# A change to a kernel

A Trainium2 kernel in raw Bass. Each change is traced through the code before it is run; then its result is given, and at the end why.

## The inputs

From the reference program:

~~~python
kernel_name = 'mk_conv_attn_hybrid_d2_conv_nhwc384_r4_77bb5d'
~~~

The reference program's inputs, by name, type and shape:

~~~text
x: float32 [8, 32, 32, 96]
L0_conv_Wg: float32 [96, 8]
L0_conv_bg: float32 [8]
L0_conv_W1: float32 [8, 96, 384]
L0_conv_b1: float32 [8, 384]
L0_conv_W2: float32 [8, 384, 96]
L0_conv_b2: float32 [8, 96]
L1_attn_w_attn: float32 [288, 96]
L1_attn_b_attn: float32 [288]
L1_attn_w_proj: float32 [96, 96]
L1_attn_b_proj: float32 [96]
L1_ffn_gate_w: float32 [96, 4]
L1_ffn_gate_b: float32 [4]
L1_ffn_w1: float32 [4, 96, 384]
L1_ffn_b1: float32 [4, 384]
L1_ffn_w2: float32 [4, 384, 96]
L1_ffn_b2: float32 [4, 96]
~~~

## The kernel

This version passes the check below. Parts that the changes do not touch are left out, as marked.

~~~python
from collections import namedtuple
from contextlib import ExitStack
import concourse.bass as bass
from concourse import mybir
F32 = mybir.dt.float32
F16 = mybir.dt.float16
BF16 = mybir.dt.bfloat16
I32 = mybir.dt.int32
U32 = mybir.dt.uint32
ALU = mybir.AluOpType
ACT = mybir.ActivationFunctionType
AX = mybir.AxisListType.X
P = 128
NIMG, T, D = 8, 1024, 96
TT = T // P
CH = 512
NC = T // CH
TC = CH // P
HID = 384
HT = HID // P
EA, EC = 8, 4
NE = EA + EC
TOP = 2
H, HD = 6, 16
TR = 3
ONE = D
B2 = ONE + 1
# ... lines 28 to 30 left out
NEG = -1.0e30
NBLK = (TOP * T + EA * (P - 1)) // P
QUADS = [range(n, min(n + TC, NBLK)) for n in range(0, NBLK, TC)]
GA, GC = len(QUADS), NC * EC
RING = 16
W1_COLS = 2 * HID
W2_COLS = HT * 2 * D
W_COLS = W1_COLS + W2_COLS
XBUFS = 4
YBUFS = 3
MAX_UNITS = [(h, i, part) for h in range(H) for i in range(TT) for part in range(1 if i < TC else 2)]
SOFT_STEPS = [(t, c, j) for t in range(2) for c in range(NC) for j in range(TC * (c + 1))]
# ... lines 43 to 45 left out
W_PARTS = NE // 2
ZEROS = 8
# ... lines 48 to 51 left out
def wait(eng, sem, value):
    if value > 0:
        eng.wait_ge(sem, value)
# ... lines 55 to 57 left out
SHARED = {"x_turn": 1, "gn_mean": 1, "gn_spread": 1, "logits_a": 1, "rank": 1, "xs_turn": 1, "x1_turn": 1, "qk": 1,
          "val": 1, "maxima": 1, "project": 1, "x2_turn": 1, "logits_c": 1, "turn_watt": 1, "turn_wp": 1}
Group = namedtuple("Group", "moe b n c e")
Step = namedtuple("Step", "phase slot up down j")
# ... lines 62 to 65 left out
def steps(it):
    for n in range(GA + 1):
        up = group_a(it, n) if n < GA else None
        down = group_a(it, n - 1) if n else group_c(it - 3, GC - 1)
        for j in range(TC):
            yield Step("a", TC * n + j, up, down, j)
    for n in range(STEPS + 2):
        yield Step("s", n, None, None, n)
    for n in range(GC):
        up = group_c(it - 2, n)
        down = group_c(it - 2, n - 1) if n else None
        for j in range(TC):
            yield Step("c", TC * n + j, up, down, j)
def maxima_at(first, last, n0, n1, off):
    return [(slot, "max", n0 + k, off) for slot, ks in spread(n1 - n0, range(first, last + 1)).items() for k in ks]
MAX_C = 26
def sorted_in(slots, off):
    return [(slot, "xs_turn", q, off) for q, slot in enumerate(slots)]
def fetches(slots):
    return [(slot, "prefetch", n, 1) for n, slot in enumerate(slots)]
NORM = [(15, "x_turn", 0, 1), (17, "x_turn", 1, 1), (18, "gn_stats", 0, 1), (20, "gn_mean", 0, 1),
        (22, "gn_spread", 0, 1), (24, "gn_apply", 0, 1), (26, "logits_a", 0, 1), (27, "route_a", 0, 1)]
ROUTE = [(0, "route_a", 1, 1), (0, "route_a", 2, 1), (2, "rank", 0, 1), (2, "exp_a", 0, 1)]
IN_A = [(4, "store", 0, -3), (8, "x_load", 0, 1), (1, "ln2", 0, -2), (3, "ln2", 1, -2),
        (5, "ln2_apply", 0, -2), (6, "ln2_apply", 1, -2), (9, "x2_turn", 0, -2), (11, "x2_turn", 1, -2),
        (13, "logits_c", 0, -2), *maxima_at(0, 24, MAX_C, MAXU, -1), (25, "maxima", 0, -1), *NORM]
IN_S = [(0, "exp_c", 0, -2), *ROUTE, (2, "gather", 0, 0), (2, "gather", 1, 0),
        (5, "route_c", 0, -2), (6, "route_c", 1, -2), (7, "route_c", 2, -2), (8, "route_c", 3, -2),
        (10, "merge", 0, 0), (11, "ln1", 0, 0), (11, "scatter", 0, 1), (11, "scatter", 1, 1), (13, "ln1_apply", 0, 0),
        (16, "merge", 1, 0), (16, "gate_a", 0, 1), (17, "ln1", 1, 0), (17, "scatter", 2, 1), (17, "scatter", 3, 1),
# ... lines 96 to 102 stand in the diff
    at = {}
    for slot, chore, unit, off in items:
        at.setdefault(slot, []).append((chore, unit, off))
    return at
# ... lines 107 to 124 stand in the diff
                (7, "x1_turn", 0, -1), (9, "x1_turn", 1, -1), (11, "qk", 0, -1), (12, "qk", 1, -1), (13, "qk", 2, -1),
                (14, "qk", 3, -1), (16, "val", 0, -1), (18, "val", 1, -1), *NORM,
                *maxima_at(20, 27, 0, MAXU, -1), (27, "maxima", 0, -1)]
    return {"a": placed(in_a), "s": placed(in_s), "c": placed(in_c)}
def chores(table, it, step):
    for name, unit, off in table[step.phase].get(step.slot, ()):
        if off is None:
            yield name, unit, 0
        elif 0 <= it + off < NIMG:
            yield name, unit, it + off
def run_chores(m, chore, some):
    for name, unit, b in some:
        before = m.k
        chore(name, unit, b)
        m.k = before + SHARED.get(name, 0)
def attended(it, phase):
    return min(max(it - 1 if phase == "a" else it, 0), NIMG)
def build(nc, x, cWg, cbg, cW1, cb1, cW2, cb2, w_attn, b_attn, w_proj, b_proj,
          fWg, fbg, fW1, fb1, fW2, fb2, out):
    nc.disable_value_cache = True
    with ExitStack() as ctx:
        def sb(name, shape, dt=F32):
            return ctx.enter_context(nc.sbuf_tensor(name, shape, dt))
        def sem(name):
            return ctx.enter_context(nc.semaphore(name))
        wring = sb("wring", [P, RING, W_COLS], F16)
        w1c = sb("w1c", [B2 + 2, EC, W1_COLS], F16)
        w2c = sb("w2c", [P, EC, HT, 2, D], F16)
        select = sb("select", [B2 + 2, P], F16)
        wga = sb("wga", [ONE + 1, EA])
        wgc = sb("wgc", [ONE + 1, EC])
        wgh = sb("wgh", [ONE + 1, EC], F16)
        wgl = sb("wgl", [ONE + 1, EC], F16)
        wqh = sb("wqh", [ONE + 1, 3 * D], F16)
        wql = sb("wql", [ONE + 1, 3 * D], F16)
        wp = sb("wp", [D, 2, D])
        ident = sb("ident", [P, P])
        identb = sb("identb", [P, P], BF16)
        mask_q = sb("mask_q", [P, P], BF16)
        mask_k = sb("mask_k", [P, P], BF16)
        before = sb("before", [P, P], BF16)
        onesb = sb("onesb", [P, P], BF16)
        group = sb("group", [D, D])
# ... lines 168 to 176 stand in the diff
        gmv = sb("gmv", [D, 2])
        gmean = sb("gmean", [D, 1])
        gdev = sb("gdev", [D, 1])
        gspread = sb("gspread", [D, 1])
        gvar = sb("gvar", [D, 1])
        grstd = sb("grstd", [D, 1])
        gshift = sb("gshift", [D, 1])
        xsf = sb("xsf", [D, 2, CH])
        xsh = sb("xsh", [ONE + 1, NBLK * P], F16)
        xsl = sb("xsl", [ONE + 1, NBLK * P], F16)
        hid = sb("hid", [P, HT, CH])
        hidh = sb("hidh", [P, 2, HT, CH], F16)
        hidl = sb("hidl", [P, 2, HT, CH], F16)
        ysort = sb("ysort", [P, YBUFS, TC, D])
# ... lines 191 to 194 left out
        maskb = sb("maskb", [P, TT + 1, EA], BF16)
# ... lines 196 to 198 left out
        gate_a = sb("gate_a", [P, TOP, TT])
# ... lines 200 to 208 left out
        past = sb("past", [1, NBLK, EA])
        expf = sb("expf", [1, NBLK])
        expert_of = sb("expert_of", [1, 2, NBLK], I32)
# ... lines 212 to 214 left out
        prob_c = sb("prob_c", [P, TT, 8])
# ... lines 216 to 228 left out
        xbh = sb("xbh", [ONE + 1, T], F16)
        xbl = sb("xbl", [ONE + 1, T], F16)
        mpart = sb("mpart", [P, H, TT, 2])
        mneg = sb("mneg", [P, P])
# ... lines 233 to 237 left out
        xch = sb("xch", [ONE + 1, T], F16)
        xcl = sb("xcl", [ONE + 1, T], F16)
        with nc.sbuf_tensor("ygot", [P, TOP, TT, D], F32) as ygot:
            pass
        xs = sb("xs", [P, NBLK, D])
        with nc.sbuf_tensor("qk_hl", [D, 2, 2, T], F16) as qk_hl:
            pass
        rb = sb("rb", [D, 2, T])
        with nc.sbuf_tensor("w1_raw", [B2 + 1, NE, HID], F32) as w1_raw, \
                nc.sbuf_tensor("w2_raw", [P, NE, HT, D], F32) as w2_raw, \
                nc.sbuf_tensor("watt", [D, 3, D], F32) as watt, \
                nc.sbuf_tensor("batt", [ONE + 1, 3 * D], F32) as batt, \
                nc.sbuf_tensor("wpad", [D, 2, TR, 32], F32) as wpad:
# ... lines 251 to 255 left out
        wq_dram = nc.dram_tensor("wq_dram", (EA, P, W_COLS), F16, kind="Internal").ap()
        xs_dram = [nc.dram_tensor(f"xs_dram{i}", (NBLK * P, D), F32, kind="Internal").ap() for i in range(2)]
        y_dram = [nc.dram_tensor(f"y_dram{i}", (NBLK * P, D), F32, kind="Internal").ap() for i in range(2)]
        qk_dram = nc.dram_tensor("qk_dram", (2, 2, D, T), F16, kind="Internal").ap()
        rsum_dram = nc.dram_tensor("rsum_dram", (H, T), F32, kind="Internal").ap()
        ps_u = [ctx.enter_context(nc.psum_tensor(f"ps_u{i}", [P, CH], F32)) for i in range(2)]
        ps_y = [ctx.enter_context(nc.psum_tensor(f"ps_y{i}", [P, CH], F32)) for i in range(2)]
        ps_r = [ctx.enter_context(nc.psum_tensor(f"ps_r{i}", [P, CH], F32)) for i in range(3)]
        ps_m = ctx.enter_context(nc.psum_tensor("ps_m", [P, CH], F32))
        soft_banks = ps_r + ps_u
        def soft_bank(k):
            return soft_banks[k % len(soft_banks)]
        def ring(b, blk):
            n = b * NBLK + blk
            return n % RING, n // RING
        wg_loaded = sem("wg_loaded")
        w1_loaded = [sem(f"w1_loaded{i}") for i in range(W_PARTS)]
# ... lines 273 to 279 stand in the diff
        m_full, m_free = sem("m_full"), sem("m_free")
        up_full, h_ready, hl_ready = sem("up_full"), sem("h_ready"), sem("hl_ready")
        y_full = sem("y_full")
        y_free = [sem("y_free_a"), sem("y_free_c")]
        y_sorted = sem("y_sorted")
        y_out = [sem(f"y_out{i}") for i in range(YBUFS)]
        gathered = [sem(f"gathered{i}") for i in range(NC)]
        mx_full, mx_free = sem("mx_full"), sem("mx_free")
        s_full, p_ready = sem("s_full"), sem("p_ready")
        pv_step, pv_free = sem("pv_step"), sem("pv_free")
        x_loaded, xt_ready = sem("x_loaded"), sem("xt_ready")
        gn_in, gn_ready = sem("gn_in"), sem("gn_ready")
        gn_var, gn_rstd = sem("gn_var"), sem("gn_rstd")
        ln1_var, ln1_rstd = sem("ln1_var"), sem("ln1_rstd")
        ln2_var, ln2_rstd = sem("ln2_var"), sem("ln2_rstd")
        margin_ready, odds_ready, mask_ready, slots_ready = (sem("margin_ready"), sem("odds_ready"),
                                                             sem("mask_ready"), sem("slots_ready"))
        scattered, xs_in, xsf_ready, xs_ready = sem("scattered"), sem("xs_in"), sem("xsf_ready"), sem("xs_ready")
        merged = sem("merged")
        xn1_ready, xn2_ready, xb_ready, xc_ready = (sem("xn1_ready"), sem("xn2_ready"), sem("xb_ready"),
                                                    sem("xc_ready"))
        shift_ready, ex_ready = sem("shift_ready"), sem("ex_ready")
        hi_ready = sem("hi_ready")
        qk_split, qk_out, qk_stacked, v_ready = sem("qk_split"), sem("qk_out"), sem("qk_stacked"), sem("v_ready")
        mneg_ready, m_split, m_stacked = sem("mneg_ready"), sem("m_split"), sem("m_stacked")
        yt_ready, sums_in, rsum_ready = sem("yt_ready"), sem("sums_in"), sem("rsum_ready")
        rsum_out, rb_in, yn_ready = sem("rsum_out"), sem("rb_in"), sem("yn_ready")
        xo_ready, out_done = sem("xo_ready"), sem("out_done")
        QK_DMAS = 2 * 3
        PER_HALF = TOP * TC
# ... lines 310 to 313 left out
        def _(sp):
            grp = Count()
            def load_w1(part):
                e = 2 * part
                w, b1, b2, e0 = (cW1, cb1, cb2, e) if e < EA else (fW1, fb1, fb2, e - EA)
                sp.dma_start(w1_raw[0:D, e:e + 2, :], w[e0:e0 + 2].rearrange("e d f -> d e f")
                             ).then_inc(w1_loaded[part], 16)
                sp.dma_start(w1_raw[ONE:ONE + 1, e:e + 2, :], b1[e0:e0 + 2].rearrange("(a e) f -> a e f", a=1)
                             ).then_inc(w1_loaded[part], 16)
                sp.dma_start(w1_raw[B2:B2 + 1, e:e + 2, 0:D], b2[e0:e0 + 2].rearrange("(a e) f -> a e f", a=1)
                             ).then_inc(w1_loaded[part], 16)
            def load_w2(part):
                e = 2 * part
                w, e0 = (cW2, e) if e < EA else (fW2, e - EA)
                sp.dma_start(w2_raw[:, e:e + 2, :, :], w[e0:e0 + 2].rearrange("e (j p) o -> p e j o", p=P)
                             ).then_inc(w2_loaded[part], 16)
            sp.dma_start(wga[0:D, :], cWg).then_inc(wg_loaded, 16)
            sp.dma_start(wga[D:D + 1, :], cbg.rearrange("(a e) -> a e", a=1)).then_inc(wg_loaded, 16)
            sp.dma_start(wgc[0:D, :], fWg).then_inc(wg_loaded, 16)
            sp.dma_start(wgc[D:D + 1, :], fbg.rearrange("(a e) -> a e", a=1)).then_inc(wg_loaded, 16)
            def load_weights():
                sp.wait_ge(zeroed, 1)
# ... lines 336 to 342 stand in the diff
                    load_w1(part)
# ... lines 344 to 349 stand in the diff
                    sp.dma_start(wpad[:, t, :, 0:HD],
                                 w_proj[:, t * TR * HD:(t + 1) * TR * HD].rearrange("o (g d) -> o g d", g=TR)
                                 ).then_inc(wproj_loaded, 16)
                sp.dma_start(wpad[:, 0, 0, HD:HD + 1], b_proj.rearrange("(o a) -> o a", a=1)).then_inc(wproj_loaded, 16)
            def keep_weights():
                sp.wait_ge(w1_ready, EA // 2)
                sp.wait_ge(w2_ready, EA // 2)
                sp.dma_start(wq_dram.rearrange("e p f -> p e f")[0:B2 + 1], wring[0:B2 + 1, 0:EA, :]
# ... lines 358 to 369 stand in the diff
                sp.dma_start(wring[:, s, :], wq_dram[bass.ds(e, 1)].rearrange("a p f -> p (a f)")
                             ).then_inc(w_in[s], 16)
            routed_end = 0
            def prefetch(b, k):
                if k == 0:
                    sp.wait_ge(slots_ready, b + 1)
                    if b:
                        sp.wait_ge(y_full, routed_end)
                for blk in range(2 * k, 2 * k + 2):
                    fetch(b, blk)
            def refill(group):
                for blk in QUADS[group.n]:
                    if blk + RING < NBLK:
# ... lines 383 to 385 left out
            def y_store(group):
                k = group.b * GA + group.n
# ... lines 388 to 406 left out
            def chore(name, k, b):
                if name == "x_load":
# ... lines 409 to 411 left out
                if name == "load_w":
                    load_weights()
                if name == "keep_w":
# ... lines 415 to 417 left out
                if name == "xs_load":
                    sp.wait_ge(scattered, 16 * TOP * TT * (b + 1))
                    wait(sp, xs_ready, GA * b)
                    if b > 1:
                        sp.wait_ge(merged, NC * b)
                    sp.dma_start(xs[:], xs_dram[b % 2].rearrange("(b q) c -> q b c", q=P)).then_inc(xs_in, 16)
# ... lines 424 to 449 left out
                if name == "split_w1" and k == W_PARTS - 1:
                    sp.wait_ge(w1_ready, W_PARTS)
                    sp.dma_start(w1c[B2 + 1:B2 + 2, :, 0:D], w1c[B2:B2 + 1, :, HID:HID + D]).then_inc(b2c_low, 16)
            for it in range(-1, LAST_IT + 1):
                table = schedule(it)
                late = None
                for s in steps(it):
                    if s.phase == "s" and s.j == 0:
                        routed_end = grp.k
                    if s.phase == "a" and s.down and not s.down.moe and s.j == TC - 1:
# ... lines 460 to 462 left out
                    if s.phase == "a" and s.j == TC - 1:
                        late = s.down if s.down and not s.down.moe else None
                        if late and late.n == GA - 1:
                            y_store(late)
                    for name, k, b in chores(table, it, s):
                        chore(name, k, b)
                    if s.up and s.j == TC - 1:
                        grp.k += 1
            sp.wait_ge(out_done, 16 * NIMG)
        @block.gpsimd
        def _(pool):
            g = nc.gpsimd
            grp = Count()
            g.memset(ident[:], 0.0)
            pool.drain()
            g.affine_select(out=ident[:], in_=ident[:], compare_op=ALU.not_equal, fill=1.0, base=0,
# ... lines 479 to 488 stand in the diff
                            pattern=[[-3, D // 3], [0, 3]], channel_multiplier=1)
# ... lines 490 to 524 stand in the diff
                            pattern=[[0, P]], channel_multiplier=1)
# ... lines 526 to 531 stand in the diff
                g.tensor_tensor(dst, var, epsilon[0:rows, 0:cols], ALU.add)
                pool.drain()
# ... lines 534 to 539 stand in the diff
                    rstd(rstd1[:, tiles], mv1[:, tiles, 1], ln1_var, ln1_rstd, NC * b + k + 1)
                if name == "ln2":
                    rstd(rstd2[:, tiles], mv2[:, tiles, 1], ln2_var, ln2_rstd, NC * b + k + 1)
                if name == "gather":
                    if k == 0:
                        for i in range(YBUFS):
                            pool.wait_ge(y_out[i], 16 * (GA // YBUFS) * (b + 1))
                        pool.wait_ge(xs_ready, GA * max(b + 1, 2))
                    for t in range(TC * k, TC * (k + 1)):
                        for n in range(TOP):
                            g.indirect_dma_start(
                                out=ygot[:, n, t, :], out_offset=None, in_=y_dram[b % 2],
                                in_offset=bass.IndirectOffsetOnAxis(ap=slots[:, b % 2, n, t:t + 1], axis=0)
                            ).then_inc(gathered[k], 16)
                if name == "scatter":
# ... lines 555 to 566 left out
            for it in range(-1, LAST_IT + 1):
                table = schedule(it)
                for s in steps(it):
# ... lines 570 to 576 left out
                    if s.up and s.j == TC - 1:
                        grp.k += 1
        @block.tensor
        def _(pe):
# ... lines 581 to 601 left out
            def logits_a(b):
# ... lines 603 to 606 left out
                for t in range(TT):
                    last = mm(ps_m[:, EA * t:EA * (t + 1)], xt[:, P * t:P * (t + 1)], wga[:])
                last.then_inc(m_full, 1)
            def rank(b):
                pe.wait_ge(mask_ready, b + 1)
                shared()
                mm(ps_m[:, 0:EA * (TT + 1)], before[:], maskb[:].rearrange("p t e -> p (t e)"), True, False)
                for t in range(TT):
                    last = mm(ps_m[:, EA * (t + 1):EA * (TT + 1)].rearrange("p (t e) -> p t e", e=EA), onesb[:],
                              maskb[:, t:t + 1, :].to_broadcast([P, TT - t, EA]), False, t == TT - 1)
                last.then_inc(m_full, 1)
            def logits_c(b):
                pe.wait_ge(xc_ready, NC * (b + 1))
                shared()
                for t in range(TT):
                    tok = slice(P * t, P * (t + 1))
                    last = split(ps_m[:, 8 * t:8 * t + EC], wgh[:], wgl[:], xch[:, tok], xcl[:, tok], False)
                last.then_inc(m_full, 1)
            def first_layer(it, phase, group, j):
# ... lines 626 to 629 left out
                if group.moe:
# ... lines 631 to 637 left out
                    wh = w1c[0:ONE + 1, group.e, P * j:P * (j + 1)]
                    wl = w1c[0:ONE + 1, group.e, HID + P * j:HID + P * (j + 1)]
                    last = split(bank[:], wh, wl, xch[:, tok], xcl[:, tok], True)
                else:
                    if j == 0:
                        pe.wait_ge(xs_ready, GA * group.b + group.n + 1)
                    for i, blk in enumerate(QUADS[group.n]):
# ... lines 645 to 647 left out
                        slot = slice(P * blk, P * (blk + 1))
                        last = split(bank[:, P * i:P * (i + 1)], wring[0:ONE + 1, s, P * j:P * (j + 1)],
                                     wring[0:ONE + 1, s, HID + P * j:HID + P * (j + 1)],
                                     xsh[:, slot], xsl[:, slot], True)
# ... lines 652 to 657 left out
            def second_layer(it, phase, group, i):
# ... lines 659 to 669 left out
                if group.moe:
                    w2 = w2c[:, group.e, :, :, :]
                    b2 = w1c[0:B2 + 2, group.e, 0:D]
                else:
                    s, _ = ring(group.b, QUADS[group.n][i])
                    w2 = wring[:, s, W1_COLS:].rearrange("p (j a d) -> p j a d", j=HT, a=2)
                    b2 = wring[0:B2 + 2, s, 0:D]
                mm(out, select[:], b2, True, False)
# ... lines 678 to 684 left out
                if i == (TC if group.moe else len(QUADS[group.n])) - 1:
                    last.then_inc(y_full, 1)
            def qk(s, c, b):
# ... lines 688 to 693 left out
                split(ps_m[0:D, :], wqh[:, w], wql[:, w], xbh[:, tok], xbl[:, tok], True).then_inc(m_full, 1)
            def values(c):
                w = slice(2 * D, 3 * D)
                shared()
                for i in range(TC):
                    tok = slice(P * (TC * c + i), P * (TC * c + i + 1))
                    last = split(ps_m[:, D * i:D * (i + 1)], wqh[:, w], wql[:, w], xbh[:, tok], xbl[:, tok], False)
                last.then_inc(m_full, 1)
            def maximum(b, k):
# ... lines 703 to 713 left out
                if diagonal:
                    last = mm(bank[:, w - P:w], identb[:], mask_q[:], False, True)
                last.then_inc(mx_full, 1)
            def soft_scores(b, n):
# ... lines 718 to 720 left out
                for g in range(TR):
# ... lines 722 to 733 left out
                    if diagonal:
                        last = mm(soft_bank(k)[:, 0:P], identb[:], mask_k[:], False, True)
                    last.then_inc(s_full, 1)
            def soft_values(b, n):
# ... lines 738 to 748 left out
                for g in range(TR):
                    last = mm(ps_y[(2 * t + c) % 2][32 * g:32 * g + 32, off:off + w],
                              vaug[:, j, t * TR + g, :], probs[:, n % 3, g, 0:w],
                              j == 0, j == TC * (c + 1) - 1)
                last.then_inc(pv_step, 1)
            def project(c):
                shared()
                for i in range(TC):
                    q = P * (TC * c + i)
                    for t in range(2):
                        last = mm(ps_m[:, D * i:D * (i + 1)], yt[:, t, q:q + P], wp[:, t, :], t == 0, t == 1)
                last.then_inc(m_full, 1)
            def chore(name, k, b):
                half = range(TC * k, TC * (k + 1))
                if name == "x_turn":
                    if k == 0:
                        pe.wait_ge(x_loaded, 16 * (b + 1))
# ... lines 766 to 772 stand in the diff
                if name == "rank":
                    if b == 0:
                        pe.wait_ge(consts, 1)
                    rank(b)
                if name == "xs_turn":
                    if k == 0:
                        pe.wait_ge(xs_in, 16 * (b + 1))
                    turn([xs[:, blk, :] for blk in QUADS[k]])
                if name == "x1_turn":
# ... lines 782 to 787 stand in the diff
                if name == "max":
                    maximum(b, k)
                if name == "maxima":
                    pe.wait_ge(mneg_ready, b + 1)
                    shared()
                    nc.tensor.transpose(ps_m[:, 0:P], mneg[:], ident[:]).then_inc(m_full, 1)
                if name == "project":
                    pe.wait_ge(yn_ready, 2 * (b + 1))
                    project(k)
                if name == "x2_turn":
                    pe.wait_ge(xn2_ready, NC * b + k + 1)
                    turn([xn[:, t, :] for t in half])
                if name == "logits_c":
                    logits_c(b)
                if name == "turn_watt":
# ... lines 803 to 806 left out
                if name == "turn_wp":
# ... lines 808 to 810 left out
                    nc.tensor.transpose(ps_m[0:D, 0:D], wpad[:, k, :, :].rearrange("o g d -> o (g d)"),
                                        ident[0:D, 0:D]).then_inc(m_full, 1)
            pe.wait_ge(ident_ready, 1)
            for it in range(-1, LAST_IT + 1):
                table = schedule(it)
                attend = 0 <= it - 1 < NIMG
                for s in steps(it):
# ... lines 818 to 828 left out
                    if s.up and s.j == TC - 1:
                        grp.k += 1
        @block.scalar
        def _(act):
# ... lines 833 to 846 left out
            def y_take(group, seq):
                k = group.b * GA + group.n
# ... lines 849 to 855 left out
            def soft(b, n):
# ... lines 857 to 862 left out
                for g in range(TR):
                    k = n * TR + g
                    act.wait_ge(s_full, SU * b + k + 1)
                    a.activation(probs[:, n % 3, g, 0:w], soft_bank(k)[:, 0:w], ACT.Exp,
                                 scale=float(HD) ** -0.5).then_inc(p_ready, 1)
            def chore(name, k, b):
                if name == "x_turn":
# ... lines 870 to 872 left out
                    a.activation(xt[0:D, CH * k:CH * (k + 1)], ps_m[0:D, :], ACT.Copy).then_inc(m_free, 1)
                if name == "xs_turn":
# ... lines 875 to 878 left out
                    wait(act, xs_ready, GA * b + k - 1)
# ... lines 880 to 882 left out
                    a.activation(xsh[0:D, P * blks[0]:P * blks[0] + w], ps_m[0:D, 0:w], ACT.Identity,
                                 bias=gshift[:], scale=grstd[:]).then_inc(m_free, 1)
                if name in ("x1_turn", "x2_turn", "qk"):
                    c = k % NC
                    tok = slice(CH * c, CH * (c + 1))
                    high, unscale = {"x1_turn": (xbh[0:D, tok], 1.0), "x2_turn": (xch[0:D, tok], 1.0),
# ... lines 889 to 896 left out
                if name == "exp_a":
# ... lines 898 to 902 left out
                if name == "val":
# ... lines 904 to 908 left out
                    a.activation(vaug[:, TC * k:TC * (k + 1), :, 0:HD],
                                 ps_m[:, 0:TC * D].rearrange("p (t h d) -> p t h d", t=TC, h=H),
# ... lines 911 to 913 left out
            for it in range(-1, LAST_IT + 1):
                table = schedule(it)
                late = None
                for s in steps(it):
# ... lines 918 to 921 left out
                    if s.phase == "a" and s.j == TC - 1:
                        late = (s.down, grp.k - 1) if s.down and not s.down.moe else None
                        if late and late[0].n == GA - 1:
# ... lines 925 to 928 left out
                    if s.up and s.j == TC - 1:
                        grp.k += 1
        @block.vector
        def _(dve):
# ... lines 933 to 957 left out
            def combine(group):
                dve.wait_ge(y_full, grp.k)
                for i in range(TC):
                    t = TC * group.c + i
                    res = xtok[:, group.b % XBUFS, t, :]
                    last = v.scalar_tensor_tensor(out=res, in0=ps_y[(grp.k - 1) % 2][:, D * i:D * (i + 1)],
# ... lines 964 to 967 left out
                if group.n == GC - 1:
# ... lines 969 to 976 left out
            def ln_apply(src, mv, rstd, rstd_in, tiles, ready):
                v.tensor_tensor(xn[:, tiles, :], src[:, tiles, :], mv[:, tiles, 0:1].to_broadcast([P, TC, D]),
# ... lines 979 to 981 left out
                v.tensor_tensor(xn[:, tiles, :], xn[:, tiles, :],
                                rstd[:, tiles].unsqueeze(2).to_broadcast([P, TC, D]), ALU.mult)
                dve.drain().then_inc(ready, 1)
            def choose(b):
                for n in range(TOP):
                    v.tensor_tensor(chosen[:, n, :, :], expert[:], order_a[:, :, n:n + 1].to_broadcast([P, TT, EA]),
# ... lines 988 to 990 left out
                v.tensor_tensor(maskb[:, 0:TT, :], chosen[:, 0, :, :], chosen[:, 1, :, :], ALU.add
                                ).then_inc(mask_ready, 1)
            def find_slots(b):
                shared()
                v.tensor_copy(place[:], ps_m[:, 0:TT * EA].rearrange("p (t e) -> p t e", e=EA))
                v.tensor_tensor(full[:], ps_m[:, TT * EA:(TT + 1) * EA].unsqueeze(2).to_broadcast([P, EA, TT]),
                                filled[:], ALU.is_gt).then_inc(m_free, 1)
# ... lines 998 to 1000 left out
                v.tensor_tensor(shifted[:], earlier[:], blocks[:].unsqueeze(1).to_broadcast([P, EA, EA]), ALU.mult)
# ... lines 1002 to 1005 left out
                v.scalar_tensor_tensor(out=ends[:], in0=blocks[:], scalar=float(P), in1=first[:], op0=ALU.mult,
# ... lines 1007 to 1010 left out
                v.tensor_tensor(past[:], starts[:], ends[0:1, :].unsqueeze(1).to_broadcast([1, NBLK, EA]), ALU.is_ge)
# ... lines 1012 to 1017 left out
                v.tensor_scalar(expert_of[:, b % 2, :], expf[:], float(EA - 1), None, ALU.min)
                dve.drain().then_inc(slots_ready, 1)
            def chore(name, k, b):
                half = range(TC * k, TC * (k + 1))
                tiles = slice(TC * k, TC * (k + 1))
                tok = slice(CH * (k % NC), CH * (k % NC + 1))
                xb = xtok[:, b % XBUFS, :, :]
                if name == "split_w1":
                    if k == 0:
                        dve.wait_ge(wg_loaded, 64)
                        split(wgh[:], wgl[:], wgc[:], WS)
                    dve.wait_ge(w1_loaded[k], 48)
                    e = 2 * k
                    dst = wring[:, e:e + 2, :] if e < EA else w1c[:, e - EA:e - EA + 2, :]
                    split(dst[0:B2 + 1, :, 0:HID], dst[0:B2 + 1, :, HID:W1_COLS], w1_raw[:, e:e + 2, :], WS)
                    dve.drain().then_inc(w1_ready, 1)
                if name == "split_w2":
                    dve.wait_ge(w2_loaded[k], 16)
                    for e in range(2 * k, 2 * k + 2):
                        dst = (wring[:, e, W1_COLS:].rearrange("p (j a d) -> p j a d", j=HT, a=2) if e < EA
# ... lines 1038 to 1043 stand in the diff
                    tile, n = (qs, H // 3) if k < 3 else (ks, H // 3) if k < 6 else (vaug, TT // 2)
                    rows = slice(n * (k % 3), n * (k % 3 + 1)) if k < 6 else slice(n * (k - 6), n * (k - 5))
                    v.memset(tile[:, rows], 0.0)
                    if k == ZEROS - 1:
                        dve.drain()
                        v.memset(vaug[:, :, :, HD:HD + 1], 1.0)
                        v.memset(ks[MROW:MROW + 2, :, :], MS)
                        dve.drain().then_inc(zeroed_late, 1)
                if name == "turn_watt":
                    shared()
                    w = slice(D * k, D * (k + 1))
                    split(wqh[0:D, w], wql[0:D, w], ps_m[0:D, 0:D], WS).then_inc(m_free, 1)
                    if k == 0:
                        dve.wait_ge(watt_loaded, 32)
                        split(wqh[ONE:ONE + 1, :], wql[ONE:ONE + 1, :], batt[ONE:ONE + 1, :], WS)
                if name == "turn_wp":
# ... lines 1060 to 1063 left out
                if name == "gn_stats":
                    dve.wait_ge(m_free, m.k)
                    for c in range(NC):
                        v.bn_stats(gst[:, c, :], xt[0:D, CH * c:CH * (c + 1)])
                    dve.drain()
                    v.bn_aggr(gmv[:], gst[:]).then_inc(gn_in, 1)
                if name == "gn_mean":
# ... lines 1071 to 1077 left out
                if name == "gn_spread":
# ... lines 1079 to 1081 left out
                if name == "gn_apply":
                    dve.wait_ge(gn_rstd, b + 1)
                    v.tensor_scalar(xt[0:D, :], xt[0:D, :], gmean[:], grstd[:], ALU.subtract, ALU.mult
# ... lines 1085 to 1088 left out
                if name == "logits_a":
# ... lines 1090 to 1093 left out
                if name == "route_a" and k == 0:
# ... lines 1095 to 1097 left out
                if name == "route_a" and k == 1:
# ... lines 1099 to 1101 left out
                if name == "route_a" and k == 2:
                    if b == 0:
                        dve.wait_ge(consts, 1)
                    choose(b)
                if name == "rank":
                    find_slots(b)
                if name == "gate_a":
# ... lines 1109 to 1111 left out
                    v.reciprocal(gate_a[:, 0, :], ginv[:])
                    dve.drain()
                    v.tensor_tensor(gate_a[:, 1, :], odds[:], gate_a[:, 0, :], ALU.mult)
                    dve.drain()
                if name == "xs_turn":
                    shared()
                    dve.wait_ge(xsf_ready, GA * b + k + 1)
# ... lines 1119 to 1121 left out
                    v.tensor_tensor(xsl[0:D, to], xsf[:, k % 2, 0:w], xsh[0:D, to], ALU.subtract)
                    dve.drain().then_inc(xs_ready, 1)
                if name == "merge":
                    dve.wait_ge(gathered[k], 16 * PER_HALF * (b + 1))
                    for n in range(TOP):
                        v.tensor_tensor(ygot[:, n, tiles, :], ygot[:, n, tiles, :],
                                        gate_a[:, n, tiles].unsqueeze(2).to_broadcast([P, TC, D]), ALU.mult)
# ... lines 1129 to 1138 left out
                if name in ("x1_turn", "x2_turn"):
                    hi, lo, ready = (xbh, xbl, xb_ready) if name == "x1_turn" else (xch, xcl, xc_ready)
# ... lines 1141 to 1146 left out
                if name == "max":
# ... lines 1148 to 1150 left out
                    v.tensor_reduce(mpart[:, h, i, part:part + 1], ps_r[k % 3][:, 0:w], AX, ALU.max
                                    ).then_inc(mx_free, 1)
                if name == "maxima":
                    dve.drain()
                    used = mneg[:, 0:H * TT]
                    v.tensor_reduce(used.rearrange("p (h i) -> p h i", h=H), mpart[:], AX, ALU.max)
# ... lines 1157 to 1169 left out
                if name == "project":
                    shared()
                    v.tensor_tensor(xb[:, tiles, :], ps_m[:, 0:TC * D].rearrange("p (t d) -> p t d", t=TC),
# ... lines 1173 to 1187 left out
                if name == "route_c" and k == 0:
                    dve.wait_ge(ex_ready, b + 1)
                    normalise(prob_c[:, :, 0:EC], ex_c[:], 0.0, 1.0)
                    dve.drain()
                if name == "route_c" and k == 1:
                    for t in range(TT):
                        v.max(top_c[:, t, :], prob_c[:, t, :])
                    dve.drain()
                if name == "route_c" and k == 2:
                    for t in range(TT):
                        v.max_index(order_c[:, t, :], top_c[:, t, :], prob_c[:, t, :])
                    dve.drain()
                if name == "route_c" and k == 3:
                    for dst, n in ((first_c, 0), (second_c, 1)):
                        v.tensor_tensor(dst[:], expert[:, :, 0:EC], order_c[:, :, n:n + 1].to_broadcast([P, TT, EC]),
                                        ALU.is_equal)
                    dve.drain()
                    v.tensor_tensor(first_c[:], first_c[:], second_c[:], ALU.add)
                    dve.drain()
                    v.tensor_tensor(ex_c[:], prob_c[:, :, 0:EC], first_c[:], ALU.mult)
# ... lines 1208 to 1213 stand in the diff
                attend = 0 <= it - 1 < NIMG
                for s in steps(it):
                    run_chores(m, chore, chores(table, it, s))
                    if s.down and s.down.moe and s.j == TC - 1:
                        combine(s.down)
                    if s.phase == "s" and attend and s.j - 1 in ends_of:
                        n = ends_of[s.j - 1]
                        dve.wait_ge(pv_step, STEPS * (it - 1) + s.j - 1)
                        v.tensor_copy(yt[:, n // NC, CH * (n % NC):CH * (n % NC + 1)], ps_y[n % 2][0:D, :]
                                      ).then_inc(pv_free, 1)
                    if s.phase == "s" and attend and s.j == STEPS + 1:
                        dve.drain().then_inc(yt_ready, 1)
                    if s.up and s.j == TC - 1:
                        grp.k += 1
# ... lines 1228 to 1245 left out
~~~

## The check

Each version is built for the chip and then run in the instruction-level simulator with its race detector on. The run must end, and the outputs must be finite and agree with the reference within bounds. A version can fail by a data race, a semaphore race, a deadlock, NaN or inf, wrong values, a read of memory that it has not written, or a refusal by the build. The simulator fills memory that was never written with NaN and refuses most reads of bytes that still belong to an earlier tile. The race detector takes semaphore waits and drains, with what follows from them, as order. Queue order serves between TensorE's matmuls and transposes, except in the row-tile case below; on another engine it does not order a compute instruction's write after an earlier compute instruction's read, whatever the distance. It also counts as data races, when nothing orders them, two engines on one PSUM bank and 32-partition quadrant, reads included; two matmuls from different row tiles of one tiling mode into one bank and quadrant; and two Pool instructions in which different Q7 cores both read or both write the same 16 partitions, the cores being counted from each operand's start partition. A wait on an engine's compute instruction covers its earlier compute instructions. Most reads of SBUF or PSUM bytes last written under another tensor's name are refused, padding included.

## Change 1, to the kernel above

~~~diff
--- before.py
+++ after.py
@@ -96,7 +96,7 @@
         (19, "ln1_apply", 1, 0), (21, "x1_turn", 0, 0), (24, "x1_turn", 1, 0)]
 IN_C = [(0, "sums", 0, -1), (1, "qk", 0, 0), (2, "xs_load", 0, 1), (3, "qk", 1, 0), (5, "qk", 2, 0), (7, "qk", 3, 0),
         (8, "sum_inverse", 0, -1), (9, "val", 0, 0), (11, "val", 1, 0),
-        *maxima_at(13, TC * GC - 1, 0, MAX_C, 0), *fetches(range(12, 28, 2)),
+        *maxima_at(15, TC * GC - 1, 0, MAX_C, 0), *fetches(range(12, 28, 2)),
         (14, "normalise_y", 0, -1), (15, "normalise_y", 1, -1),
         *sorted_in(range(13, 31, 3), 1), (27, "project", 0, -1), (30, "project", 1, -1)]
 def placed(items):
@@ -107,18 +107,23 @@
 def schedule(it):
     in_a, in_s, in_c = IN_A, IN_S, IN_C
     if it == -1:
-        in_a = [(0, "x_load", 0, 1), (1, "load_w", 0, None), *((n, ("split_w1", "split_w2")[n % 2], n // 2, None)
-                                                             for n in range(4)), *NORM]
-        in_s = [*ROUTE, *((3, "scatter", n, 1) for n in range(4)), (3, "gate_a", 0, 1),
-                *((4 + n, ("split_w1", "split_w2")[n % 2], 2 + n // 2, None) for n in range(4)),
-                (9, "keep_w", 0, None)]
-        in_c = [(1, "xs_load", 0, 1), *sorted_in(range(GA), 1), *fetches(range(2, 10))]
+        in_a = [(0, "x_load", 0, 1), (1, "load_w", 0, None),
+                *((n, ("split_w1", "split_w2")[n % 2], n // 2, None) for n in range(2)), *NORM]
+        in_s = [*ROUTE, *((3, "scatter", n, 1) for n in range(4)), (3, "gate_a", 0, 1), (3, "ones", 0, None),
+                *((4 + n, ("split_w1", "split_w2")[n % 2], 1 + n // 2, None) for n in range(6)),
+                (10, "xs_load", 0, 1), (10, "x_load", 0, 2), (11, "keep_w", 0, None), (12, "consts", 0, None)]
+        in_c = [*sorted_in(range(GA), 1), *fetches(range(2, 10))]
     if it == 0:
-        in_a = [*NORM, (0, "x_load", 0, 1), *((n, ("split_w1", "split_w2")[n % 2], 4 + n // 2, None) for n in range(4)),
-                *((5 + n, "turn_watt", n, None) for n in range(3)), *((8 + n, "turn_wp", n, None) for n in range(2)),
-                *((10 + n, "zero", n, None) for n in range(ZEROS))]
-        in_s = [*ROUTE, *((3, "scatter", n, 1) for n in range(4)), (4, "gather", 0, 0), (4, "gather", 1, 0)]
-        in_c = [(2, "xs_load", 0, 1), *fetches(range(2, 10)), *sorted_in(range(4, 4 + GA), 1)]
+        in_a = [*((slot, name, k, 1) for slot, name, k in
+                  ((0, "x_turn", 0), (1, "x_turn", 1), (2, "gn_stats", 0), (3, "gn_mean", 0), (5, "gn_spread", 0),
+                   (7, "gn_apply", 0), (8, "logits_a", 0), (9, "route_a", 0), (9, "route_a", 1), (10, "route_a", 2),
+                   (11, "rank", 0), (12, "exp_a", 0), (14, "scatter", 0), (18, "scatter", 1), (22, "scatter", 2),
+                   (26, "scatter", 3))),
+                *((13 + n, ("split_w1", "split_w2")[n % 2], 4 + n // 2, None) for n in range(4)),
+                *((17 + n, "turn_watt", n, None) for n in range(3)), *((20 + n, "turn_wp", n, None) for n in range(2)),
+                *((20 + n, "zero", n, None) for n in range(ZEROS))]
+        in_s = [(0, "gather", 0, 0), (0, "gather", 1, 0)]
+        in_c = [(0, "xs_load", 0, 1), *fetches(range(1, 9)), *sorted_in(range(2, 2 + GA), 1)]
     if it == 1:
         in_a = [(0, "x_load", 0, 1), (2, "merge", 0, -1), (2, "ln1", 0, -1), (3, "ln1_apply", 0, -1),
                 (5, "merge", 1, -1), (5, "gate_a", 0, 0), (5, "ln1", 1, -1), (6, "ln1_apply", 1, -1),
@@ -168,9 +173,9 @@
         expert = sb("expert", [P, TT, 8], I32)
         power = sb("power", [P, TT])
         epsilon = sb("epsilon", [P, TT])
-        filled = sb("filled", [P, EA, TT])
+        filled = sb("filled", [P, EA, TT], I32)
         earlier = sb("earlier", [P, EA, EA])
-        starts = sb("starts", [1, NBLK, EA])
+        starts = sb("starts", [1, NBLK, EA], I32)
         xtok = sb("xtok", [P, XBUFS, TT, D])
         xt = sb("xt", [ONE + 1, T])
         gst = sb("gst", [D, NC, 6])
@@ -273,7 +278,7 @@
         w2_loaded = [sem(f"w2_loaded{i}") for i in range(W_PARTS)]
         watt_loaded, wproj_loaded = sem("watt_loaded"), sem("wproj_loaded")
         ident_ready, zeroed, consts, zeroed_late = sem("ident_ready"), sem("zeroed"), sem("consts"), sem("zeroed_late")
-        zeroed_next = sem("zeroed_next")
+        consts_late, xs_zero, ones_ready = sem("consts_late"), sem("xs_zero"), sem("ones_ready")
         w1_ready, w2_ready, watt_ready = sem("w1_ready"), sem("w2_ready"), sem("watt_ready")
         wq_out, b2c_low, xs_zeroed = sem("wq_out"), sem("b2c_low"), sem("xs_zeroed")
         w_in = [sem(f"w_in{i}") for i in range(RING)]
@@ -336,7 +341,7 @@
                 for part in range(EA // 2):
                     load_w1(part)
                     load_w2(part)
-                sp.wait_ge(zeroed_next, 1)
+                sp.wait_ge(xs_zero, 1)
                 for n in range(2):
                     sp.dma_start(xs_dram[n].rearrange("(b q) c -> q b c", q=P), xs[:]).then_inc(xs_zeroed, 16)
                 for part in range(EA // 2, W_PARTS):
@@ -344,6 +349,7 @@
                     load_w2(part)
                 load_attention()
             def load_attention():
+                sp.wait_ge(consts, 1)
                 sp.dma_start(watt[:], w_attn.rearrange("(s o) i -> o s i", s=3)).then_inc(watt_loaded, 16)
                 sp.dma_start(batt[D:D + 1, :], b_attn.rearrange("(a o) -> a o", a=1)).then_inc(watt_loaded, 16)
                 for t in range(2):
@@ -358,12 +364,13 @@
                              ).then_inc(wq_out, 16)
                 sp.dma_start(wq_dram.rearrange("e p f -> p e f")[B2 + 1:P, :, W1_COLS:],
                              wring[B2 + 1:P, 0:EA, W1_COLS:]).then_inc(wq_out, 16)
-                sp.dma_start(wq_dram[:, B2 + 1:P, 0:W1_COLS].rearrange("e p f -> p e f"),
-                             wring[B2 + 1:P, EA:2 * EA, 0:W1_COLS]).then_inc(wq_out, 16)
-                sp.wait_ge(wq_out, 48)
+                for n in range(2):
+                    sp.dma_start(wq_dram[:, B2 + 1:P, HID * n:HID * (n + 1)].rearrange("e p f -> p e f"),
+                                 wring[B2 + 1:P, 0:EA, W1_COLS:W1_COLS + HID]).then_inc(wq_out, 16)
+                sp.wait_ge(wq_out, 64)
                 sp.dma_start(wq_dram[:, B2 + 1:B2 + 2, 0:D].rearrange("e a f -> a e f"),
                              wring[B2:B2 + 1, 0:EA, HID:HID + D]).then_inc(wq_out, 16)
-                sp.wait_ge(wq_out, 64)
+                sp.wait_ge(wq_out, 80)
             def fetch(b, blk):
                 s, _ = ring(b, blk)
                 e = sp.value_load(expert_of[0:1, b % 2, blk:blk + 1], min_val=0, max_val=EA - 1)
@@ -479,10 +486,15 @@
                             pattern=[[-1, P]], channel_multiplier=1)
             pool.drain().then_inc(ident_ready, 1)
             g.memset(group[:], 1.0 / 3.0)
-            for tile, value in ((epsilon, 1e-5), (power, -0.5), (wpad, 0.0)):
+            for tile, value in ((epsilon, 1e-5), (power, -0.5), (wpad, 0.0), (onesb, 1.0), (before, 1.0), (maskb, 0.0),
+                                (earlier, float(P)), (select, 1.0)):
                 g.memset(tile[:], value)
+            g.iota(expert[:], pattern=[[0, TT], [1, 8]], base=0, channel_multiplier=0)
+            g.iota(filled[:], pattern=[[0, EA], [P, TT]], base=0, channel_multiplier=0)
             pool.drain()
-            g.memset(w1_raw[ONE:B2 + 1, 0:EA, :], 0.0)
+            g.iota(starts[:], pattern=[[P, NBLK], [0, EA]], base=0, channel_multiplier=0)
+            pool.drain()
+            g.memset(xt[ONE:ONE + 1, :], 1.0)
             pool.drain()
             grouped = group[:].rearrange("p (a r) -> p a r", r=3)
             g.affine_select(out=grouped, in_=grouped, compare_op=ALU.is_ge, fill=0.0, base=0,
@@ -490,35 +502,7 @@
             pool.drain()
             g.affine_select(out=grouped, in_=grouped, compare_op=ALU.is_ge, fill=0.0, base=2,
                             pattern=[[3, D // 3], [0, 3]], channel_multiplier=-1)
-            pool.drain().then_inc(zeroed, 1)
             pool.drain()
-            g.memset(w1_raw[ONE:B2 + 1, EA:NE, :], 0.0)
-            pool.drain()
-            g.memset(xs[:], 0.0)
-            pool.drain().then_inc(zeroed_next, 1)
-            g.iota(expert[:], pattern=[[0, TT], [1, 8]], base=0, channel_multiplier=0)
-            for tile, value in ((prob_c, -1.0), (identb, 0.0), (mask_q, 0.0), (mask_k, 0.0), (mpart, NEG),
-                                (mneg, 0.0), (onesb, 1.0), (before, 1.0), (select, 1.0), (maskb, 0.0)):
-                g.memset(tile[:], value)
-            pool.drain()
-            g.memset(wring[96:P, EA:2 * EA, 0:W1_COLS], 0.0)
-            pool.drain()
-            for tile, value in ((xt, 1.0), (xsh, 1.0), (xsl, 0.0), (xbh, 1.0), (xbl, 0.0), (xch, 1.0), (xcl, 0.0)):
-                g.memset(tile[ONE:ONE + 1, :], value)
-            pool.drain()
-            for n in range(TT):
-                g.memset(filled[:, :, n:n + 1], float(P * n))
-            g.memset(earlier[:], float(P))
-            pool.drain()
-            for n in range(NBLK):
-                g.memset(starts[:, n:n + 1, :], float(P * n))
-            pool.drain()
-            g.affine_select(out=identb[:], in_=identb[:], compare_op=ALU.not_equal, fill=1.0, base=0,
-                            pattern=[[-1, P]], channel_multiplier=1)
-            g.affine_select(out=mask_q[:], in_=mask_q[:], compare_op=ALU.is_ge, fill=NEG, base=0,
-                            pattern=[[-1, P]], channel_multiplier=1)
-            g.affine_select(out=mask_k[:], in_=mask_k[:], compare_op=ALU.is_ge, fill=NEG, base=0,
-                            pattern=[[1, P]], channel_multiplier=-1)
             g.affine_select(out=before[:], in_=before[:], compare_op=ALU.is_ge, fill=0.0, base=-1,
                             pattern=[[1, P]], channel_multiplier=-1)
             g.affine_select(out=select[:], in_=select[:], compare_op=ALU.is_ge, fill=0.0, base=-B2,
@@ -526,6 +510,21 @@
             g.affine_select(out=earlier[:], in_=earlier[:], compare_op=ALU.is_ge, fill=0.0, base=-1,
                             pattern=[[1, EA], [-1, EA]], channel_multiplier=0)
             pool.drain().then_inc(consts, 1)
+            def late_constants():
+                for tile, value in ((prob_c, -1.0), (identb, 0.0), (mask_q, 0.0), (mask_k, 0.0), (mpart, NEG),
+                                    (mneg, 0.0)):
+                    g.memset(tile[:], value)
+                pool.drain()
+                for tile, value in ((xbh, 1.0), (xbl, 0.0), (xch, 1.0), (xcl, 0.0)):
+                    g.memset(tile[ONE:ONE + 1, :], value)
+                pool.drain()
+                g.affine_select(out=identb[:], in_=identb[:], compare_op=ALU.not_equal, fill=1.0, base=0,
+                                pattern=[[-1, P]], channel_multiplier=1)
+                g.affine_select(out=mask_q[:], in_=mask_q[:], compare_op=ALU.is_ge, fill=NEG, base=0,
+                                pattern=[[-1, P]], channel_multiplier=1)
+                g.affine_select(out=mask_k[:], in_=mask_k[:], compare_op=ALU.is_ge, fill=NEG, base=0,
+                                pattern=[[1, P]], channel_multiplier=-1)
+                pool.drain().then_inc(consts_late, 1)
             def rstd(dst, var, ready, done, n):
                 pool.wait_ge(ready, n)
                 rows, cols = dst.shape
@@ -534,6 +533,8 @@
                 g.tensor_tensor(dst, dst, power[0:rows, 0:cols], ALU.pow).then_inc(done, 1)
             def chore(name, k, b):
                 tiles = slice(TC * k, TC * (k + 1))
+                if name == "consts":
+                    late_constants()
                 if name == "gn_spread":
                     rstd(grstd[:], gvar[:], gn_var, gn_rstd, b + 1)
                 if name == "ln1":
@@ -766,7 +767,7 @@
                     turn([xtok[:, b % XBUFS, t, :] for t in half])
                 if name in ("gn_mean", "gn_spread"):
                     if b == 0:
-                        pe.wait_ge(zeroed, 1)
+                        pe.wait_ge(consts, 1)
                     group_mean(1 if name == "gn_mean" else 2, b)
                 if name == "logits_a":
                     logits_a(b)
@@ -782,6 +783,8 @@
                     pe.wait_ge(xn1_ready, NC * b + k + 1)
                     turn([xn[:, t, :] for t in half])
                 if name == "qk":
+                    if b == 0 and k == 0:
+                        pe.wait_ge(consts_late, 1)
                     qk(k // NC, k % NC, b)
                 if name == "val":
                     values(k)
@@ -1038,6 +1041,10 @@
                                else w2c[:, e - EA, :, :, :])
                         split(dst[:, :, 0, :], dst[:, :, 1, :], w2_raw[:, e, :, :], WS)
                     dve.drain().then_inc(w2_ready, 1)
+                if name == "ones":
+                    v.memset(xsh[ONE:ONE + 1, :], 1.0)
+                    v.memset(xsl[ONE:ONE + 1, :], 0.0)
+                    dve.drain()
                 if name == "zero":
                     if k == 0:
                         dve.drain()
@@ -1208,6 +1215,10 @@
                     dve.drain()
                     normalise(gates_c[:], ex_c[:], 1e-9, WS)
                     dve.drain()
+            v.memset(w1_raw[ONE:B2 + 1, :, :], 0.0)
+            dve.drain().then_inc(zeroed, 1)
+            v.memset(xs[:], 0.0)
+            dve.drain().then_inc(xs_zero, 1)
             ends_of = {TC: 0, TC + 2 * TC: 1, TC + 3 * TC: 2, 2 * (TC + 2 * TC): 3}
             for it in range(-1, LAST_IT + 1):
                 table = schedule(it)
~~~

### Trace

1. Hunks in order.
- `IN_C`: the first `max` slot moves from 13 to 15.
- `schedule(-1)`: splits are respread, a `ones` chore is added, `xs_load` and the `x_load` of image 1 go to s slot 10, `keep_w` to 11, `consts` to 12.
- `schedule(0)`: image 1's norm, routing and scatters go into phase a; splits, `turn_*` and `zero` move later; `gather` goes to s slot 0; `xs_load`, fetches and `xs_turn` move two slots earlier, one for the fetches.
- `filled`, `starts` become I32.
- Semaphores: `zeroed_next` goes; `consts_late`, `xs_zero`, `ones_ready` come.
- SP: waits `xs_zero`; `load_attention` waits `consts`; `keep_w` takes its filler from other `wring` bytes, counts 64 and 80.
- Pool: preamble shortened, `late_constants` split off.
- PE: `gn_mean` waits `consts`; the first `qk` waits `consts_late`.
- DVE: `ones` chore, and preamble memsets of `w1_raw` rows and `xs`.

2. Sizes. NBLK = 3064//128 = 23, QUADS has 6 entries, GA = 6, GC = 8. Phase a has 28 slots, s has 26, c has 32. The new highest slots (a 27, s 12, c 31) all exist, so no chore is dropped. Split parts: it -1 phase a gives part 0, s slots 4 to 9 give 1, 2, 3; it 0 slots 13 to 16 give 4, 5. All six are covered once.

3. `maxima_at(15, 31, 0, 26, 0)`: does it disturb order? The same 26 units are spread over 17 slots instead of 19, in the same sequence, so the `ps_r[k % 3]` numbering is unchanged. They still follow `qk` at slots 1 to 7.

4. `keep_w`: are the filler bytes written? It reads `wring[98:128, 0:8, 768:1152]`. `split_w2` writes all 128 partitions of columns 768 to 1343 of slots 0 to 7, with `dve.drain().then_inc(w2_ready, 1)`, and SP waits for 4. Rows 98 and up of columns 0:384 and 384:768 in `wq_dram` are filled by two DMAs, disjoint from the first two. Four DMAs give 64, then row 98's columns 0:96 are overwritten, then 80. Row 98 is the low half of b2; PE reads rows 0:99 only in columns 0:96 and rows 0:97 for W1, so the filler never reaches a W1 or b2 product. The removed memset of `wring[96:P, EA:2*EA, ...]` has no reader left: fetches fill whole slots.

5. Preamble of DVE. `v.memset(w1_raw[ONE:B2 + 1, :, :], 0.0)` starts at partition 96, two rows, then `zeroed`; SP waits it before `load_w1`. Every part is covered, including EA to NE. `xs` is zeroed, then `xs_zero`, then SP's two DMAs to `xs_dram`. No semaphore that DVE awaits precedes these, so SP cannot hang here. `wpad` is still zeroed by Pool; its DMA now follows `sp.wait_ge(consts, 1)`.

6. Pool preamble: do different Q7 cores touch one group of partitions unordered? All memsets and iotas start at partition 0. The one exception, `xt[ONE:ONE + 1, :]` at 96, has a drain before and after. In `late_constants` the four rows at 96 stand between drains. The two `grouped` selects are separated by a drain, and `before`, `select`, `earlier` were memset two or more drains earlier. Closed by those drains.

7. Values. `filled` iota `[[0, EA], [P, TT]]` gives 128·t; `starts` `[[P, NBLK], [0, EA]]` gives 128·n: 0, 128, ..., 2816, the former floats. DVE compares them with fp32 operands; the Trainium skill, VectorE page, says compute is fp32 and integers are converted, exact below 2^24. `filled` is the sole SBUF input beside a PSUM one; `starts` and `ends[0:1]` both start at partition 0. Legal.

8. Who waits for what was in `consts`? PE waits it at `gn_mean` of image 0, before `logits_a` reads `xt[96]`, before `rank` and before `select`. DVE waits it in `route_a` 2, covering `expert`, `filled`, `earlier`, `starts`, `maskb`. For the late group (`prob_c`, `identb`, masks, `mpart`, `mneg`, rows of `xbh`, `xch`): PE waits `consts_late` at `qk` 0 of image 0, at it 1 slot 11. `max` begins at slot 20; DVE writes `mpart` after waiting PE work issued later than that wait, so the order is transitive. `route_c` of image 0 comes in it 2. Closed.

9. `ones`: `xsh[96]`, `xsl[96]` written by DVE at it -1 s slot 3 and drained. PE's first read follows `xs_ready`, incremented by a later DVE drain. `ones_ready` is unused, which is harmless.

10. `x_load` of image 1: may its increments satisfy `pe.wait_ge(x_loaded, 16)` for image 0? On SP, `xs_load` stands before it in slot 10 and waits `scattered` at 256, which depends on `slots_ready`, hence on PE past its x wait. Ordered.

11. Hang at it -1: SP at s 10 waits scatters (Pool s 3), which need DVE s 2; then SP at 11 needs splits at DVE s 4 to 9, whose loads were issued in slot 1. No cycle.

12. Hang at it 0: SP at a slot 15 waits `w1_ready` 6 for `split_w1` 5. DVE must pass its slots 0 to 15; PE by then works on groups 0 to 3, blocks 0 to 15, all prefetched (8 × 2 = 16). Three `ysort` buffers cover groups 0 to 2. Closed. Pool's scatter at 14 needs DVE slot 11, also earlier. `gather` waits `xs_ready` 12, i.e. image 1's `xs_turn` in phase c; that needs `xs_load` after all scatters, which stand before `gather` on Pool (a 14 to 26). No cycle; Pool has no printed chore between.

13. Early reuse by image 1 at it 0. `xt`: ACT's write follows image 1's transposes on PE, after image 0's `logits_a`. `slots` and `expert_of` have two halves. `odds` for image 0 is consumed by `gate_a` at it -1 s 3, drained before image 1's `route_a`; image 1's is consumed at it 1 slot 5, before image 2's `exp_a`. `xsh` for image 1 is written after PE's `xs_turn`, which follows every phase a first layer.

14. `zero` 0 and 1 (slots 20, 21) now run beside `turn_wp` 1 (slot 21). Could `qs` rows share bytes with `wpad`? The overlay's lines are left out. `wpad` comes last there: offset 18432 + 13824 + 1152 + 1152 = 34560 bytes from the start. `zero` 0 and 1 clear only two thirds of `qs`. No printed line places `qs` there, so no fault is shown. Splits and `batt` reads precede `drain` in `zero` 0.

15. Weighing: no fault was found. The riskiest accesses are the new filler read in `keep_w`, closed by `sp.wait_ge(w2_ready, EA // 2)`, and the late constants, closed by `pe.wait_ge(consts_late, 1)`. The residual doubt is the unseen overlay of step 14. The forecast is a pass.

Verdict before the run: it passes the check (chance of passing: 77 in 100).

### Result

The version passed the check. It also gave the right result on a Trainium2 chip.

## Why change 1 passed

A near version failed with a data race:

~~~text
RaceCondition: Single-core race (core 0)
WRITE(wpad) without proper synchronization with prior op WRITE(wpad) which is Pool instruction #11, but this WRITE is only synchronized with Pool instructions through #4. The current op is SDMA packets on HWDGE queue of SP (qSPDynamicHW) engines 0,1,2,3,4,5,6,7,8,9,10,11,12,13,14,15 (#33 on engine 0).
Prior Instruction I-3139 :  PL Memset out=[dt.float32@wpad_set:[[192, 96], [1, 192]]] mode=Const constant=0 
[cut]
~~~

From that version to this one:

~~~diff
--- before.py
+++ after.py
@@ -97,5 +97,5 @@
 IN_C = [(0, "sums", 0, -1), (1, "qk", 0, 0), (2, "xs_load", 0, 1), (3, "qk", 1, 0), (5, "qk", 2, 0), (7, "qk", 3, 0),
         (8, "sum_inverse", 0, -1), (9, "val", 0, 0), (11, "val", 1, 0),
-        *maxima_at(13, TC * GC - 1, 0, MAX_C, 0), *fetches(range(12, 28, 2)),
+        *maxima_at(15, TC * GC - 1, 0, MAX_C, 0), *fetches(range(12, 28, 2)),
         (14, "normalise_y", 0, -1), (15, "normalise_y", 1, -1),
         *sorted_in(range(13, 31, 3), 1), (27, "project", 0, -1), (30, "project", 1, -1)]
@@ -108,9 +108,9 @@
     in_a, in_s, in_c = IN_A, IN_S, IN_C
     if it == -1:
-        in_a = [(0, "x_load", 0, 1), (1, "load_w", 0, None), (1, "x_load", 0, 2),
+        in_a = [(0, "x_load", 0, 1), (1, "load_w", 0, None),
                 *((n, ("split_w1", "split_w2")[n % 2], n // 2, None) for n in range(2)), *NORM]
         in_s = [*ROUTE, *((3, "scatter", n, 1) for n in range(4)), (3, "gate_a", 0, 1), (3, "ones", 0, None),
                 *((4 + n, ("split_w1", "split_w2")[n % 2], 1 + n // 2, None) for n in range(6)),
-                (10, "xs_load", 0, 1), (11, "keep_w", 0, None), (12, "consts", 0, None)]
+                (10, "xs_load", 0, 1), (10, "x_load", 0, 2), (11, "keep_w", 0, None), (12, "consts", 0, None)]
         in_c = [*sorted_in(range(GA), 1), *fetches(range(2, 10))]
     if it == 0:
@@ -350,4 +350,5 @@
                 load_attention()
             def load_attention():
+                sp.wait_ge(consts, 1)
                 sp.dma_start(watt[:], w_attn.rearrange("(s o) i -> o s i", s=3)).then_inc(watt_loaded, 16)
                 sp.dma_start(batt[D:D + 1, :], b_attn.rearrange("(a o) -> a o", a=1)).then_inc(watt_loaded, 16)
~~~

The easiest place to break was the zeroing of `wpad`. Pool clears it in the preamble with `(wpad, 0.0)`, and SP then loads `w_proj` and `b_proj` into parts of it.

In the kernel before the change, the order came from `zeroed`. Pool raised it with `pool.drain().then_inc(zeroed, 1)` after the `wpad` memset, and SP waits `sp.wait_ge(zeroed, 1)` at the head of `load_weights`. The change moves `zeroed` to DVE, after the `w1_raw` memset, and `xs_zero` is raised by DVE too. Neither says anything about Pool any more. `load_attention` therefore needs its own wait, and the version has it: `sp.wait_ge(consts, 1)`, raised by a Pool drain that ends the preamble.

The near version lacks that line. Its message names an SP DMA write of `wpad` against the Pool memset, instruction #11, with SP synchronized with Pool only through #4. Which of the `wpad` DMAs it was is not named. The other differing hunks move `x_load` and `max`; neither touches `wpad`.

The deciding rule is in the check: semaphore waits and drains, with what follows from them, count as order. The message confirms that none reached the memset. The wait closes no cycle, since the preamble up to `consts` shows no wait on another engine.

The trace in hindsight. The forecast was right. Step 5 decided it: "its DMA now follows `sp.wait_ge(consts, 1)`". It did not say that `zeroed` had carried this order before, and step 15 ranked other accesses as riskier. The recounted values hold: 23 blocks, 28, 26 and 32 slots, 17 against 19 `max` slots, 64 and 80, 256, 12, and 34560 bytes. Step 14 left the overlay open, since its lines are left out; its offset for `wpad` assumes that the five tensors of the printed `with` are packed in order. The passing run shows no race there in the simulator, and the right result on the chip agrees for that run.

To carry over. When a change moves the increment of a semaphore to another engine, list every access, read or write, that the old increment covered. Here the Pool memset of `wpad` lost its cover when `zeroed` went to DVE and `zeroed_next` gave way to `xs_zero`, raised by DVE too, and needed a wait on `consts`.
